# A change to a kernel

A Trainium2 kernel in raw Bass. Each change is traced through the code before it is run; then its result is given, and at the end why.

## The inputs

The reference program's inputs, by name, type and shape:

~~~text
x: float32 [16, 512, 64, 64]
L0_conv_K_w: float32 [49, 512]
L0_conv_K_b: float32 [49]
L0_conv_conv0_w: float32 [512, 512]
L0_conv_conv0_b: float32 [512]
L0_conv_ln_w: float32 [512, 7, 7]
L0_conv_ln_b: float32 [512, 7, 7]
L0_conv_conv1_w: float32 [512, 512]
L0_conv_conv1_b: float32 [512]
L1_conv_weights1: float32 [64, 64, 64, 64]
L1_conv_weights2: float32 [64, 64, 64, 64]
~~~

## The kernel

This version passes the check below. Parts that the changes do not touch are left out, as marked.

~~~python
import numpy as np
from contextlib import ExitStack
import concourse.bass as bass
from concourse import mybir
from concourse.alu_op_type import AluOpType as ALU
F32 = mybir.dt.float32
ACT = mybir.ActivationFunctionType
AX = mybir.AxisListType
P = 128
B, C, H, W = 16, 512, 64, 64
HW = H * W
K = 7
TAPS = K * K
PAD = K // 2
T = C // P
GN_EPS = 1e-5
LN_EPS = 1e-5
GN_CH = 16
EROWS = 8
KBLK = H // EROWS + 1
WP = W + 2 * PAD
ERUN = KBLK * WP
XCH = EROWS * ERUN
COPIES = 4
LOADED = 2
QCH = P // (COPIES * EROWS)
QUADS = P // (QCH * EROWS)
SLOTS = QCH * QUADS
G = C // SLOTS
JQ = 2
BAND = 3 * EROWS - 1
BROW = COPIES * BAND * JQ
WIN = 2 * EROWS * JQ
XR = 4
WR = 4
GH = G // 2
TK = 64
# ... lines 38 to 62 stand in the diff
        def sb(name, shape):
            return ctx.enter_context(nc.sbuf_tensor(name, shape, F32))
        def sem(name):
            return ctx.enter_context(nc.semaphore(name))
        xt = sb("xt", [P, T, HW])
        xp = sb("xp", [P, EROWS, KBLK, WP])
        z = sb("z", [P, HALF])
        e_t = sb("e_t", [P, 2, NB])
        x_t = sb("x_t", [P, 2, C])
        kw = sb("kw", [P, T, TK])
        kws = sb("kws", [P, T, TK])
        kb2 = sb("kb2", [P, 1])
        c0 = sb("c0", [P, T, C])
        c1 = sb("c1", [P, T, C])
        c0b = sb("c0b", [P, T])
        c1b = sb("c1b", [P, T])
        lnw = sb("lnw", [P, T, TAPS])
        lnb = sb("lnb", [P, T, TAPS])
        ident = sb("ident", [P, P])
        group_avg = sb("group_avg", [P, P])
        all_avg = sb("all_avg", [P, P])
        peer = sb("peer", [P, P])
# ... lines 85 to 87 left out
        step_mask = sb("step_mask", [P, G])
# ... lines 89 to 108 left out
        fmask = sb("fmask", [P, T, G])
        bandw = sb("bandw", [P, T, COPIES, BAND, JQ])
        cbias = sb("cbias", [P, G])
        xs = sb("xs", [P, XR, QUADS, ERUN])
        bands = sb("bands", [P, G * QUADS, WIN])
        ws = sb("ws", [P, WR, QUADS, 2, QCH, WIN // 2])
        ch_mask = sb("ch_mask", [P, QCH])
        stage = sb("stage", [P, 2, 2, NB])
        def bank(name):
            return ctx.enter_context(nc.psum_tensor(name, [P, NB], F32))
        conv_ps = [bank("conv_ps0"), bank("conv_ps1")]
        turn_ps = [bank("turn_ps0"), bank("turn_ps1")]
        eturn_ps = bank("eturn_ps")
        taps_ps = bank("taps_ps")
        small_ps = bank("small_ps")
        bias_ps = bank("bias_ps")
        mean_ps, var_ps = small_ps[:, 0:T], small_ps[:, T:2 * T]
        zb_ps, peer_ps, tot_ps = small_ps[:, 8:9], small_ps[:, 10:11], small_ps[:, 12:13]
        lnm_ps, lnv_ps = small_ps[:, 14:15], small_ps[:, 16:17]
        fil_ps = small_ps[:, 32:32 + T * TAPS].rearrange("p (t k) -> p t k", t=T)
        fil2_ps = small_ps[:, 256:256 + T * TAPS].rearrange("p (t k) -> p t k", t=T)
        consts_in = sem("consts_in")
# ... lines 131 to 137 stand in the diff
        xs_in = [sem(f"xs_in{i}") for i in range(XR)]
        xs_clear = sem("xs_clear")
        shifted = sem("shifted")
        step_done = sem("step_done")
        evacuated = sem("evacuated")
        stored = [sem("stored0"), sem("stored1")]
        passed = sem("passed")
        pool_passed = sem("pool_passed")
        sp_passed = sem("sp_passed")
        dve_step = sem("dve_step")
        act_root = sem("act_root")
        act_exp = sem("act_exp")
        act_eturn = sem("act_eturn")
        s_stat = sem("s_stat")
        s_dev = sem("s_dev")
        s_var = sem("s_var")
        s_kws = sem("s_kws")
        s_z = sem("s_z")
        s_zmax = sem("s_zmax")
        s_nzmax = sem("s_nzmax")
        s_rsum = sem("s_rsum")
        s_xt = sem("s_xt")
        s_tapsn = sem("s_tapsn")
        s_fil = sem("s_fil")
        s_fmv = sem("s_fmv")
        s_lndev = sem("s_lndev")
        s_lnvar = sem("s_lnvar")
        s_relu = sem("s_relu")
        s_fmask = sem("s_fmask")
        s_band = sem("s_band")
        cbias_set = sem("cbias_set")
# ... lines 169 to 174 stand in the diff
            if batches > peeled:
                with eng.Fori(0, batches - peeled) as b:
                    body(b)
            for b in range(max(batches - peeled, 0), batches):
                body(b)
        def plan(b):
            if b is None:
                return False, 0
            if isinstance(b, int) and b == batches - 1:
                return True, None
            return True, b + 1
        @block.sync
        def _(sp):
            for dst, src in ((kw, kw_t), (kb2, k_b), (c0, c0_t), (c1, c1_t), (c0b, c0_b), (c1b, c1_b),
                             (lnw, ln_w), (lnb, ln_b), (ident, consts["ident"]), (group_avg, consts["group_avg"]),
                             (all_avg, consts["all_avg"]), (peer, consts["peer"]), (both, consts["both"]),
                             (fold, consts["fold"]), (slot_sel, consts["slot_sel"]), (step_mask, consts["step_mask"]),
                             (ch_mask, consts["ch_mask"])):
                sp.dma_start(dst[:], src).then_inc(consts_in, 16)
            sp.wait_ge(xs_clear, 1)
            def load_bands(b, h):
                if not (isinstance(b, int) and b == 0):
                    sp.wait_ge(expanded, b * (2 * G) - 2 * G + 2 * GH * (h + 1) + 2)
                    sp.sem_inc(sp_passed, 1)
                sp.wait_ge(band_stored, b * (16 * T) + 16 * T)
                sp.sem_inc(sp_passed, 1)
                for j in range(COPIES):
                    for ch in range(QCH):
                        off = (GH * h * SLOTS + ch) * BROW + j * BAND * JQ
                        row = band[b, off:off + WIN]
                        src = bass.AP(row.tensor, row.offset, [[JQ, EROWS], [QCH * BROW, GH * QUADS], [1, WIN]])
                        p0 = (j * QCH + ch) * EROWS
                        sp.dma_start(bands[p0:p0 + EROWS, GH * QUADS * h:GH * QUADS * (h + 1), :], src
                                     ).then_inc(bands_in[h], 16)
            def load_step(b, g):
                sp.wait_ge(step_done, b * G + g + 1)
                img = xpad[b, g * SLOTS * XCH:(g + 1) * SLOTS * XCH].rearrange("(q p w) -> p q w", q=QUADS, w=ERUN)
# ... lines 212 to 218 stand in the diff
                        load_bands(b, 1)
                    if g == BANDS_IN and not last:
                        load_bands(b + 1, 0)
            load_bands(0, 0)
            with sp.Fori(0, batches - 1) as b:
                batch(b, False)
            batch(batches - 1, True)
        @block.gpsimd
# ... lines 227 to 235 stand in the diff
                pool.wait_ge(step_done, b * G + g + 1 + XR - WR)
                for s in range(2):
                    lo = (1 - s) * EROWS * JQ
                    win = bands[:, QUADS * g:QUADS * (g + 1), lo:lo + WIN // 2]
# ... lines 240 to 263 stand in the diff
                        dst = band[b].rearrange("(g s w) -> s g w", g=G, s=SLOTS)[4 * t:4 * t + 4]
                        pool.dma_start(dst, bandw[:, t].rearrange("p j u q -> p (j u q)")).then_inc(band_stored, 16)
# ... lines 266 to 281 stand in the diff
            act.wait_ge(consts_in, NCONST)
# ... lines 283 to 295 stand in the diff
                if g == 0:
                    act.wait_ge(pe_step["cbias"], b + 1)
                    nc.scalar.copy(cbias[:], bias_ps[:, 0:G]).then_inc(cbias_set, 1)
                    act.wait_ge(cbias_set, b + 1)
                if g % 2 == 0:
                    act.wait_ge(stored[s], b * (16 * EROWS * G // 4) + 16 * EROWS * (g // 4) + 16)
                nc.scalar.activation(stage[:, s, g % 2, :], conv_ps[g % 2][:], ACT.Identity,
                                     bias=cbias[:, g:g + 1]).then_inc(evacuated, 1)
                if g % 2:
                    act.wait_ge(evacuated, b * G + g + 1 + 2)
                    img = y_out[b].rearrange("(s g) (k e) w -> e s g k w", g=G, e=EROWS)
                    for e in range(EROWS):
                        act.dma_start(img[e, :, g - 1:g + 1], stage[e::EROWS, s].rearrange("p g (k w) -> p g k w", w=W)
                                      ).then_inc(stored[s], 16)
            def prep_at(b, g):
                if g in XP_AT:
                    pad_copy(b, XP_AT[g])
                if g == ROOT_AT:
                    act.wait_ge(s_var, b + 1)
                    nc.scalar.activation(root[:], var[:], ACT.Sqrt).then_inc(act_root, 1)
                if g == EXP_AT:
                    act.wait_ge(s_nzmax, b + 1)
                    nc.scalar.activation(z[:], z[:], ACT.Exp, bias=nzmax[:, 0:1], accum_out=esum[:, 0:1]).then_inc(act_exp, 1)
                if g in ETURN_AT:
                    r = ETURN_AT.index(g)
                    act.wait_ge(pe_step["eturn"], 4 * b + r + 1)
                    if r >= 2:
                        act.wait_ge(pe_step["taps"], b * 16 + 4 * (r - 1))
                    nc.scalar.copy(e_t[:, r % 2, :], eturn_ps[:]).then_inc(act_eturn, 1)
# ... lines 325 to 327 left out
            def body(b):
                conv, a = plan(b)
                for g in range(G):
                    if conv:
                        evacuate(b, g)
                    if a is not None:
                        prep_at(a, g)
            over_batches(act, body)
            for s in range(2):
                act.wait_ge(stored[s], batches * 16 * EROWS * G // 4 + 16)
        @block.vector
        def _(dve):
            dve.wait_ge(consts_in, NCONST)
            dve.wait_ge(xs_clear, 2)
            v = nc.vector
            n = [0]
            base = [0]
            def done(ins):
                ins.then_inc(dve_step, 1)
                n[0] += 1
            def settle():
                dve.wait_ge(dve_step, base[0] + n[0])
            def shift(b, g):
                half = LOADED * QCH * EROWS
                dve.wait_ge(xs_in[g % XR], b * (16 * LOADED * G // XR) + 16 * LOADED * (g // XR + 1))
                v.tensor_copy(xs[half:2 * half, g % XR, :, 0:ERUN - LOADED], xs[0:half, g % XR, :, LOADED:ERUN]
                              ).then_inc(shifted, 1)
# ... lines 355 to 361 stand in the diff
                dve.sem_inc(passed, 1)
                for t in range(T):
                    done(v.bn_aggr(mv[:, t, :], stats[:, t].rearrange("p i s -> p (i s)")))
                settle()
# ... lines 366 to 372 stand in the diff
                settle()
                done(v.tensor_tensor(dev[:], dev[:], dev[:], ALU.mult))
                settle()
                v.tensor_tensor(dev[:], dev[:], mv[:, :, 1], ALU.add).then_inc(s_dev, 1)
            def group_var(b):
                dve.wait_ge(pe_step["var"], b + 1)
                v.tensor_scalar(var[:], var_ps, GN_EPS, None, ALU.add).then_inc(s_var, 1)
            def group_rstd(b):
                dve.wait_ge(act_root, 2 * b + 1)
                done(v.reciprocal(rstd[:], root[:]))
                settle()
                done(v.tensor_tensor(newt[:], rstd[:], rstd[:], ALU.mult))
                dve.wait_ge(s_var, b + 1)
                settle()
                done(v.tensor_tensor(newt[:], newt[:], var[:], ALU.mult))
                settle()
                done(v.tensor_scalar(newt[:], newt[:], -0.5, 1.5, ALU.mult, ALU.add))
                settle()
                done(v.tensor_tensor(rstd[:], rstd[:], newt[:], ALU.mult))
                settle()
                for t in range(T):
                    done(v.tensor_scalar(kws[:, t, :], kw[:, t, :], rstd[:, t:t + 1], None, ALU.mult))
                settle()
                dve.sem_inc(s_kws, 1)
            def logit_bias(b):
                dve.wait_ge(pe_step["zbias"], b + 1)
                done(v.tensor_tensor(zbias[:], kb2[:], zb_ps, ALU.subtract))
                settle()
            def logits(b, i):
                dve.wait_ge(pe_step["logits"], 4 * b + i + 1)
                v.tensor_scalar(z[:, i * NB:(i + 1) * NB], turn_ps[i % 2][:], zbias[:, 0:1], None, ALU.add).then_inc(s_z, 1)
            def logit_max(b):
                dve.wait_ge(s_z, 4 * b + 4)
                v.tensor_reduce(zmax[:], z[:], AX.X, ALU.max).then_inc(s_zmax, 1)
            def peer_max(b):
                dve.wait_ge(pe_step["peer"], b + 1)
# ... lines 409 to 411 left out
            def total(b):
                dve.wait_ge(pe_step["total"], b + 1)
                v.reciprocal(rsum[:], tot_ps).then_inc(s_rsum, 1)
            def turned(b, k):
                for i in (2 * k, 2 * k + 1):
                    dve.wait_ge(pe_step["xturn"], 32 * b + i + 1)
                    if k:
                        dve.wait_ge(pe_step["taps"], 16 * b + k)
                    v.tensor_copy(x_t[:, i % 2, :], turn_ps[i % 2][:]).then_inc(s_xt, 1)
            def normalise(b):
                dve.wait_ge(pe_step["taps"], 16 * b + 16)
                dve.wait_ge(s_rsum, b + 1)
                v.tensor_scalar(taps_n[:], taps_ps[:], rsum[:, 0:1], None, ALU.mult).then_inc(s_tapsn, 1)
            def taps(b):
                dve.wait_ge(pe_step["fold"], b + 1)
# ... lines 427 to 430 left out
                dve.sem_inc(s_fil, 1)
            def conv0(b):
                dve.wait_ge(pe_step["conv0"], b + 1)
# ... lines 434 to 437 left out
                dve.sem_inc(passed, 1)
                v.bn_aggr(fmv[:], fstat[:]).then_inc(s_fmv, 1)
            def ln_mean(b):
                dve.wait_ge(pe_step["lnm"], b + 1)
# ... lines 442 to 448 left out
            def ln_var(b):
                dve.wait_ge(pe_step["lnv"], b + 1)
# ... lines 451 to 471 left out
            def conv1(b):
                dve.wait_ge(pe_step["conv1"], b + 1)
# ... lines 474 to 482 left out
                rows = fil[:].rearrange("p t (i j) -> p t i j", j=K)
                for j in range(K):
                    done(v.tensor_copy(bandw[:, :, j % COPIES, EROWS + 1:EROWS + 1 + K, j // COPIES], rows[:, :, :, j]))
                settle()
                dve.sem_inc(s_band, 1)
# ... lines 488 to 494 left out
                dve.sem_inc(s_fmask, 1)
            pieces = {f.__name__: f for f in (group_mean, group_var, group_rstd, logit_bias, logit_max, peer_max, total,
# ... lines 497 to 499 left out
            for i in range(16):
                pieces[f"turned{i}"] = lambda b, i=i: turned(b, i)
            chunks = T * HW // NB
            per_step = chunks // (G - STATS_AT)
            def body(b):
                conv, a = plan(b)
                if a is None:
                    more = False
                else:
                    more = not (isinstance(a, int) and a == batches - 1)
                    n[0], base[0] = 0, a * DVE_STEPS + chunks + T
                for g in range(G):
                    if conv and g + AHEAD < G:
                        shift(b, g + AHEAD)
                    elif a is not None and g + AHEAD >= G:
                        shift(a, g + AHEAD - G)
                    if a is not None:
                        for name in DVE_AT.get(g, ()):
                            pieces[name](a)
                    if more and g >= STATS_AT:
                        for i in range(per_step):
                            stats_of(a + 1, per_step * (g - STATS_AT) + i)
                        if g == G - 1:
                            stats_end(a + 1)
                if more:
                    assert n[0] == DVE_STEPS, n
            for i in range(chunks):
                stats_of(0, i)
            stats_end(0)
            over_batches(dve, body, peeled=2)
        @block.tensor
        def _(pe):
# ... lines 532 to 552 stand in the diff
            def var_(b):
                pe.wait_ge(s_dev, b + 1)
                mm(var_ps, group_avg[:], dev[:], start=True, stop=True).then_inc(pe_step["var"], 1)
            def logit_bias(b):
                pe.wait_ge(s_kws, b + 1)
                for h in range(2):
                    for t in range(T):
                        ins = mm(zb_ps[TK * h:TK * h + TK], kws[:, t, :], mean[:, t:t + 1], start=t == 0, stop=t == T - 1)
                ins.then_inc(pe_step["zbias"], 1)
            def logits(b, i):
                if i >= 2:
                    pe.wait_ge(s_z, 4 * b + i - 1)
                else:
                    pe.wait_ge(s_xt, 32 * b)
                for t in range(T):
                    for h in range(2):
                        ins = mm(turn_ps[i % 2][TK * h:TK * h + TK, :], kws[:, t, :],
                                 xt[:, t, HALF * h + NB * i:HALF * h + NB * (i + 1)], start=t == 0, stop=t == T - 1)
                ins.then_inc(pe_step["logits"], 1)
            def peer_max(b):
                pe.wait_ge(s_zmax, b + 1)
                mm(peer_ps, peer[:], zmax[:], start=True, stop=True).then_inc(pe_step["peer"], 1)
            def total(b):
                pe.wait_ge(act_exp, b + 1)
                mm(tot_ps, both[:], esum[:], start=True, stop=True).then_inc(pe_step["total"], 1)
            def gather(b, i):
                if i < 16 and i % 4 == 0:
                    if i:
                        pe.wait_ge(act_eturn, 4 * b + i // 4)
                    for k in range(4):
                        ins = nc.tensor.transpose(eturn_ps[:, k * P:(k + 1) * P], z[:, (i + k) * P:(i + k + 1) * P], ident[:])
                    ins.then_inc(pe_step["eturn"], 1)
                if i < 16:
                    for h in range(2):
                        if i:
                            pe.wait_ge(s_xt, 32 * b + 2 * (i - 1) + h + 1)
                        elif h == 0:
                            pe.wait_ge(s_z, 4 * b + 4)
                        for t in range(T):
                            ins = nc.tensor.transpose(turn_ps[h][:, t * P:(t + 1) * P],
                                                      xt[:, t, HALF * h + P * i:HALF * h + P * (i + 1)], ident[:])
                        ins.then_inc(pe_step["xturn"], 1)
                if i:
# ... lines 596 to 600 left out
                    for h in range(2):
                        pe.wait_ge(s_xt, 32 * b + 2 * k + h + 1)
                        lhs = e_t[:, (k // 4) % 2, (k % 4) * P + TK * h:(k % 4) * P + TK * h + TK]
                        ins = mm(taps_ps[TK * h:TK * h + TK, :], lhs, x_t[:, h, :], start=k == 0, stop=k == 15)
                    ins.then_inc(pe_step["taps"], 1)
            def taps(b):
                pe.wait_ge(s_tapsn, b + 1)
                for t in range(T):
                    ins = mm(fil_ps[:, t, :], taps_n[:, t * P:(t + 1) * P], fold[:], start=t == 0, stop=t == T - 1,
                             skip_group_check=True)
                ins.then_inc(pe_step["fold"], 1)
            def dense(b, weights, src, dst, ready, signal):
                pe.wait_ge(ready, b + 1)
                for o in range(T):
                    for t in range(T):
                        ins = mm(dst[:, o, :], weights[:, t, o * P:(o + 1) * P], src[:, t, :], start=t == 0, stop=t == T - 1)
                ins.then_inc(signal, 1)
            def ln_mean(b):
                pe.wait_ge(s_fmv, b + 1)
                mm(lnm_ps, all_avg[:], fmv[:, 0:1], start=True, stop=True).then_inc(pe_step["lnm"], 1)
            def ln_var(b):
                pe.wait_ge(s_lndev, b + 1)
                mm(lnv_ps, all_avg[:], ln_s[:, 1:2], start=True, stop=True).then_inc(pe_step["lnv"], 1)
            def bias_fold(b):
                pe.wait_ge(s_fmask, b + 1)
                if not (isinstance(b, int) and b == 0):
                    pe.wait_ge(cbias_set, b)
                for t in range(T):
                    ins = mm(bias_ps[:, 0:G], slot_sel[:, t, :], fmask[:, t, :], start=t == 0, stop=t == T - 1)
                ins.then_inc(pe_step["cbias"], 1)
            steps = {"mean": mean_, "var": var_, "logit_bias": logit_bias, "peer_max": peer_max, "total": total,
                     "taps": taps, "ln_mean": ln_mean, "ln_var": ln_var, "bias_fold": bias_fold,
                     "conv0": lambda b: dense(b, c0, fil, fil2_ps, s_fil, pe_step["conv0"]),
                     "conv1": lambda b: dense(b, c1, fil0, fil_ps, s_relu, pe_step["conv1"])}
            for i in range(4):
                steps[f"logits{i}"] = lambda b, i=i: logits(b, i)
            for i in range(17):
                steps[f"gather{i}"] = lambda b, i=i: gather(b, i)
# ... lines 639 to 649 stand in the diff
    i = np.arange(P)
    f = np.float32
    group_avg = (i[:, None] // GN_CH == i[None] // GN_CH).astype(f) / f(GN_CH)
    peer = (i[:, None] == (i[None] + TK) % P).astype(f)
    fold = np.zeros((P, TAPS), f)
    for h in range(2):
        fold[TK * h + np.arange(TAPS), np.arange(TAPS)] = 1
    slot_sel = np.zeros((P, T, P), f)
    for t in range(T):
        slot_sel[:, t, :] = (4 * t + i[:, None] // G == i[None] // EROWS)
    step_mask = (i[:, None] % G == np.arange(G)[None]).astype(f)
    ident = np.eye(P, dtype=f)
    ch_mask = (i[:, None] // EROWS % QCH == np.arange(QCH)[None]).astype(f)
    return {"ch_mask": ch_mask, "ident": ident, "group_avg": group_avg, "all_avg": np.full((P, P), 1 / P, f), "peer": peer,
            "both": ident + peer, "fold": fold, "slot_sel": slot_sel, "step_mask": step_mask}
def layer0_layouts(K_w, K_b, c0_w, c0_b, ln_w, ln_b, c1_w, c1_b):
    def taps(a):
        return a.reshape(*a.shape[:-1], K, K)[..., ::-1, :].reshape(a.shape)
    def rows(a):
        return np.ascontiguousarray(a.reshape(T, P, -1).transpose(1, 0, 2))
    kw_t = np.zeros((C, TK), np.float32)
    kw_t[:, :TAPS] = taps(K_w.T)
    k_b = np.zeros((2, TK), np.float32)
    k_b[:, :TAPS] = taps(K_b)
    return {"kw_t": rows(kw_t), "k_b": k_b.reshape(P, 1), "c0_t": rows(c0_w.T), "c1_t": rows(c1_w.T),
            "c0_b": rows(c0_b)[:, :, 0], "c1_b": rows(c1_b)[:, :, 0],
            "ln_w": rows(taps(ln_w.reshape(C, TAPS))), "ln_b": rows(taps(ln_b.reshape(C, TAPS)))}
FCH = 64
HALFK = H // 2 + 1
SGRP = FCH // GN_CH
RI = 2
SPEC = W * RI
KQ = 16
def forward(nc, y_out, spec, consts, batches):
    with ExitStack() as ctx:
        def sb(name, shape):
            return ctx.enter_context(nc.sbuf_tensor(name, shape, F32))
        def sem(name):
            return ctx.enter_context(nc.semaphore(name))
        img = sb("img", [P, 2, FCH, W])
# ... lines 690 to 702 left out
        h_ps = [ctx.enter_context(nc.psum_tensor(f"h_ps{i}", [P, NB], F32)) for i in range(2)]
        w_ps = [ctx.enter_context(nc.psum_tensor(f"w_ps{i}", [P, NB], F32)) for i in range(2)]
# ... lines 705 to 719 left out
        NW = HALFK // 3
        STEPS = 20
        block = ctx.enter_context(nc.Block())
        def pairs(eng, body):
            with eng.Fori(0, batches // 2) as i:
# ... lines 725 to 727 left out
        def _(sp):
            for dst, src in ((half_avg, consts["half_avg"]), (fh, consts["fh"]), (fw, consts["fw"])):
                sp.dma_start(dst[:], src).then_inc(consts_in, 16)
            def body(b, k, b0):
                sp.wait_ge(img_used, b + 1)
                for blk in range(2):
                    lo = blk * (C - FCH)
                    sp.dma_start(img[FCH * blk:FCH * (blk + 1), k], y_out[b, lo:lo + FCH].rearrange("c h w -> h c w")
# ... lines 736 to 738 left out
        def _(pool):
            def body(b, k, b0):
# ... lines 741 to 743 left out
                pool.sem_inc(spec_free, 1)
            pairs(pool, body)
        @block.vector
        def _(dve):
            v = nc.vector
            counts = []
            def body(b, k, b0):
                n = [0]
                def done(ins):
                    ins.then_inc(dve_step, 1)
# ... lines 754 to 758 left out
                size = GN_CH * W
# ... lines 760 to 763 left out
                dve.sem_inc(passed, 1)
# ... lines 765 to 767 left out
                dve.sem_inc(s_stat, 1)
# ... lines 769 to 792 left out
                for g in range(SGRP):
                    part = flat[:, size * g:size * (g + 1)]
                    v.tensor_scalar(part, part, mean[:, g:g + 1], rstd[:, g:g + 1], ALU.subtract, ALU.mult).then_inc(s_norm, 1)
# ... lines 796 to 802 left out
            dve.sem_inc(xh_done, 2)
            dve.sem_inc(s_norm, 1)
            dve.sem_inc(spec_free, 2)
# ... lines 806 to 808 left out
        def _(act):
            act.sem_inc(zh_done, 2)
            def body(b, k, b0):
                act.wait_ge(s_var, b + 1)
                nc.scalar.activation(root[:], var[:], ACT.Sqrt).then_inc(s_root, 1)
                for i in range(NH):
# ... lines 815 to 817 left out
                    src = h_ps[i % 2][:, 0:4 * 2 * HALFK].rearrange("p (c g k) -> p c g k", c=4, g=2)
                    nc.scalar.copy(zh[:, k, :, 4 * i:4 * i + 4, :].rearrange("p g c k -> p c g k"), src).then_inc(zh_done, 1)
            pairs(act, body)
        @block.tensor
        def _(pe):
            mm = nc.tensor.matmul
            pe.wait_ge(consts_in, 48)
            pe.sem_inc(img_used, 2)
            def body(b, k, b0):
                pe.wait_ge(s_stat, b + 1)
                mm(s_ps[:, 0:SGRP], half_avg[:], mv[:, :, 0], start=True, stop=True).then_inc(pe_mean, 1)
                pe.wait_ge(s_dev, b + 1)
                mm(s_ps[:, SGRP:2 * SGRP], half_avg[:], dev[:], start=True, stop=True).then_inc(pe_var, 1)
                pe.wait_ge(s_norm, b * SGRP + SGRP + 1)
                for i in range(NH):
                    pe.wait_ge(zh_done, b * NH + i + 1)
                    for c in range(4):
                        for r in range(RI):
                            ins = mm(h_ps[i % 2][FCH * r:FCH * r + FCH, 2 * HALFK * c:2 * HALFK * (c + 1)],
                                     img[:, k, 4 * i + c, :], fh[:, r, :], start=True, stop=True)
                    ins.then_inc(h_done, 1)
                pe.wait_ge(h_done, b * NH + NH)
                pe.sem_inc(img_used, 1)
                pe.wait_ge(zh_done, b * NH + NH + 2)
                for i in range(NW):
                    pe.wait_ge(xh_done, b * NW + i + 1)
                    for j in range(3):
                        lhs = zh[:, k].rearrange("p g c k -> p (g c) k")[:, :, 3 * i + j]
                        ins = mm(w_ps[(k * NW + i) % 2][:, SPEC * j:SPEC * (j + 1)], lhs, fw[:], start=True, stop=True)
                    ins.then_inc(w_done, 1)
            pe.sem_inc(w_done, 1)
            pairs(pe, body)
def mix(nc, w1, w2, spec, mixed, cols, consts, batches):
    with ExitStack() as ctx:
        def sb(name, shape):
            return ctx.enter_context(nc.sbuf_tensor(name, shape, F32))
        def sem(name):
            return ctx.enter_context(nc.semaphore(name))
        rows_a = sb("rows_a", [P, 2, FCH, 2 * W])
        rows_b = sb("rows_b", [P, 2, FCH, 2 * W])
        even = sb("even", [P, 2, KQ, 2 * FCH])
        xk = sb("xk", [P, 2, batches, W, RI])
        xr = sb("xr", [P, 2, W, RI, batches])
        yk = sb("yk", [P, W // 4, P])
        yt = sb("yt", [P, batches * P])
        zt = sb("zt", [P, batches * P])
        gw = sb("gw", [P, P])
        m_ps = [ctx.enter_context(nc.psum_tensor(f"m_ps{i}", [P, NB], F32)) for i in range(2)]
# ... lines 866 to 871 left out
        turned = sem("m_turned")
# ... lines 873 to 882 left out
        NC = batches * P // NB
        RB = RI * batches
# ... lines 885 to 891 left out
        def _(sp):
            sp.dma_start(gw[:], consts["gw"]).then_inc(consts_in, 16)
            for blk, w in ((0, w1), (1, w2)):
                sp.dma_start(rows_a[FCH * blk:FCH * (blk + 1), 1, :, 0:W], w[:, :, 0, :]).then_inc(w0_in, 16)
            def load_rows(kx, ring):
                for blk, w in ((0, w1), (1, w2)):
                    part = slice(FCH * blk, FCH * (blk + 1))
                    sp.dma_start(rows_a[part, ring].rearrange("p o (r w) -> p o r w", r=2), w[:, :, bass.ds(kx, 2), :]
                                 ).then_inc(w_in[ring], 16)
                    sp.dma_start(rows_b[part, ring].rearrange("p o (r w) -> p o r w", r=2), w[:, :, bass.ds(H - 1 - kx, 2), :]
# ... lines 902 to 909 left out
            with sp.Fori(0, HALFK // 4 - 1) as i:
                for j in range(4):
# ... lines 912 to 915 left out
                    sp.wait_ge(turned, kx)
                    load_spec(kx + 1, j % 2)
                    sp.wait_ge(y_out, kx * 128)
                    sp.sem_inc(passed, 1)
                    sp.wait_ge(c_done, kx * NC)
                    load_mixed(kx - 1)
            for kx in range(HALFK - 4, HALFK + 1):
# ... lines 923 to 925 left out
                if kx + 1 < HALFK:
                    sp.wait_ge(turned, kx)
                    load_spec(kx + 1, (kx + 1) % 2)
                sp.wait_ge(y_out, kx * 128)
                sp.sem_inc(passed, 1)
# ... lines 931 to 933 left out
        def _(dve):
# ... lines 935 to 937 left out
            def body(kx, par, ring, first):
                a_row, b_row = (0, 1) if first else (1, 0)
                a, bb = rows_a[:, ring], rows_b[:, ring]
                if isinstance(kx, int):
                    dve.wait_ge(w0_in, 32)
                    bb, b_row = a, 0
                elif first:
                    dve.wait_ge(w_in[ring], 16 * (kx - 1 - 2 * ring) + 64)
                a = a[:, :, W * a_row:W * (a_row + 1)]
                bb = bb[:, :, W * b_row:W * (b_row + 1)]
                for i in range(W // KQ):
                    dve.wait_ge(mixed_done, 4 * kx + i + 3)
                    for blk in range(2):
                        part = slice(FCH * blk, FCH * (blk + 1))
                        out = even[part, i % 2, :, FCH * blk:FCH * (blk + 1)].rearrange("p k o -> p o k")
                        top = W - KQ * i
                        if i == 0:
                            v.tensor_tensor(out[:, :, 0:1], a[part, :, 0:1], bb[part, :, 0:1], ALU.add).then_inc(even_parts, 1)
                            v.tensor_tensor(out[:, :, 1:KQ], a[part, :, 1:KQ], bb[part, :, W - KQ + 1:W][:, :, ::-1], ALU.add
                                            ).then_inc(even_parts, 1)
                        else:
                            v.tensor_tensor(out, a[part, :, KQ * i:KQ * (i + 1)], bb[part, :, top - KQ + 1:top + 1][:, :, ::-1],
                                            ALU.add).then_inc(even_parts, 1)
                    dve.wait_ge(even_parts, 10 * kx + 2 * i + 4)
                    dve.sem_inc(even_done, 1)
            frequencies(dve, body)
        @block.scalar
        def _(act):
            act.sem_inc(y_copied, 2)
            act.sem_inc(c_copied, 2)
            def turn(kx, par):
                act.wait_ge(xk_in[par], (kx - par) * 8 + 16)
                act.wait_ge(mixed_done, 4 * kx)
                nc.scalar.copy(xr[:, par], xk[:, par].rearrange("p b k r -> p k r b")).then_inc(turned, 1)
            def mix_out(kx):
                for i in range(4):
# ... lines 974 to 976 left out
                    nc.scalar.copy(yk[:, 4 * i:4 * i + 4].rearrange("p s c -> p (s c)"), m_ps[i % 2][:]
                                   ).then_inc(y_copied, 1)
                act.wait_ge(y_copied, 4 * kx + 4 + 2)
                dst = mixed[kx].rearrange("(s q r) b c -> q r b s c", q=4, r=RI)
                for q in range(4):
                    for r in range(RI):
                        p0 = q * 32 + r * batches
                        act.dma_start(dst[q, r], yk[p0:p0 + batches]).then_inc(y_out, 16)
            def inverse_out(kx):
                for i in range(NC):
# ... lines 987 to 989 left out
                    nc.scalar.copy(zt[:, NB * i:NB * (i + 1)], c_ps[i % 2][:]).then_inc(c_copied, 1)
                act.wait_ge(c_copied, kx * NC + NC + 2)
                dst = cols.rearrange("w r b c -> w r (b c)")
                act.dma_start(dst[:, kx, :], zt[0:W]).then_inc(z_out, 16)
                im = H + (kx > 0) if isinstance(kx, int) and kx in (0, HALFK - 1) else H // 2 + kx
                act.dma_start(dst[:, im, :], zt[W:2 * W]).then_inc(z_out, 16)
# ... lines 996 to 1012 left out
        def _(pe):
            mm = nc.tensor.matmul
            pe.wait_ge(consts_in, 16)
            pe.wait_ge(cleared, 1)
            pe.sem_inc(mixed_done, 4)
            pe.sem_inc(c_done, NC)
            def products(kx, par):
                pe.wait_ge(turned, kx + 1)
                for i in range(4):
                    pe.wait_ge(even_done, 4 * kx + i + 1)
                    pe.wait_ge(y_copied, 4 * kx + i + 1)
                    for s in range(4):
                        for q in range(4):
                            kw = 16 * i + 4 * s + q
                            lhs = xr[:, par, kw].rearrange("p r b -> p (r b)")
                            ins = mm(m_ps[i % 2][32 * q:32 * q + RB, P * s:P * (s + 1)], lhs, even[:, i % 2, kw % KQ, :],
                                     start=True, stop=True)
                    ins.then_inc(mixed_done, 1)
            def inverse(kx):
                pe.wait_ge(yt_in, 16 * kx + 16)
                for i in range(NC):
                    pe.wait_ge(c_copied, kx * NC + i + 1)
                    mm(c_ps[i % 2][:], gw[:], yt[:, NB * i:NB * (i + 1)], start=True, stop=True).then_inc(c_done, 1)
# ... lines 1036 to 1041 left out
def backward(nc, y_out, cols, consts, batches):
    with ExitStack() as ctx:
        def sb(name, shape):
            return ctx.enter_context(nc.sbuf_tensor(name, shape, F32))
        def sem(name):
            return ctx.enter_context(nc.semaphore(name))
        zb = sb("zb", [P, 2, W // 2, P])
        xb = sb("xb", [P, 2, HW])
        gh = sb("gh", [P, P])
        ps = [ctx.enter_context(nc.psum_tensor(f"d_ps{i}", [P, NB], F32)) for i in range(4)]
# ... lines 1052 to 1057 left out
        ND = W // 2 // 4
        block = ctx.enter_context(nc.Block())
        def pairs(eng, body):
            with eng.Fori(0, batches // 2) as i:
# ... lines 1062 to 1064 left out
        def _(sp):
            sp.dma_start(gh[:], consts["gh"]).then_inc(consts_in, 16)
            for k in range(2):
                sp.sem_inc(outs[k], 16)
            def body(b, k, b0):
                src = cols[:, 0:H, b, :].rearrange("(u v) r c -> v r u c", v=2)
                for v in range(2):
                    if v == 0:
                        sp.wait_ge(added, b * ND - ND + 4 + 2 * ND)
                    sp.dma_start(zb[H * v:H * (v + 1), k], src[v]).then_inc(zb_in[k], 16)
                sp.wait_ge(outs[k], b0 * 16 + 16)
                for blk in range(2):
                    lo = blk * (C - FCH)
                    sp.dma_start(xb[FCH * blk:FCH * (blk + 1), k], y_out[b, lo:lo + FCH].rearrange("c h w -> c (h w)")
# ... lines 1079 to 1081 left out
        def _(pe):
            pe.wait_ge(consts_in, 16)
            def body(b, k, b0):
                pe.wait_ge(zb_in[k], b0 * 16 + 32)
                for i in range(ND):
                    pe.wait_ge(added, b * ND + i + 1 + 2 * ND)
                    for j in range(4):
                        ins = nc.tensor.matmul(ps[i % 4][:, P * j:P * (j + 1)], zb[:, k, 4 * i + j, :], gh[:], start=True, stop=True)
                    ins.then_inc(d_done, 1)
            pairs(pe, body)
        @block.vector
        def _(dve):
            dve.sem_inc(added, 4 + 2 * ND)
            def body(b, k, b0):
                dve.wait_ge(xb_in[k], b0 * 16 + 32)
                img = xb[:, k].rearrange("p (h w) -> p w h", w=W)
# ... lines 1098 to 1103 left out
        def _(act):
            def body(b, k, b0):
                act.wait_ge(added, b * ND + ND + 4 + 2 * ND)
                for blk in range(2):
                    lo = blk * (C - FCH)
                    act.dma_start(y_out[b, lo:lo + FCH].rearrange("c h w -> c (h w)"), xb[FCH * blk:FCH * (blk + 1), k]
                                  ).then_inc(outs[k], 16)
            pairs(act, body)
            for k in range(2):
                act.wait_ge(outs[k], 16 * batches + 16)
def layer1_constants():
# ... lines 1115 to 1123 left out
    fw = np.zeros((RI, W, W, RI))
    fw[0, :, :, 0], fw[1, :, :, 0], fw[0, :, :, 1], fw[1, :, :, 1] = cos, sin, -sin, cos
    gw = np.zeros((W, RI, RI, W))
    gw[:, 0, 0], gw[:, 1, 0], gw[:, 0, 1], gw[:, 1, 1] = cos, -sin, sin, cos
    rows = np.zeros((H, H))
    rows[:HALFK] = 2 * cos[:HALFK]
    rows[0] /= 2
    rows[HALFK - 1] /= 2
    rows[HALFK:] = -2 * sin[1:HALFK - 1]
    rows /= 2 * HW
    gh = np.zeros((2, H, 2, H))
    gh[0, :, 0], gh[1, :, 1] = rows, rows
    half = np.zeros((P, P))
    half[:FCH, :FCH] = half[FCH:, FCH:] = 1 / FCH
    return {"half_avg": half.astype(f), "fh": fh.reshape(P, RI, 2 * HALFK).astype(f), "fw": fw.reshape(P, SPEC).astype(f),
            "gw": gw.reshape(P, P).astype(f), "gh": gh.reshape(P, P).astype(f)}
def build(nc, ap, out, consts):
    def scratch(name, shape):
        return nc.dram_tensor(name, shape, F32).ap()
    layer0(nc, ap["x"], out, scratch("xpad", [B, G * SLOTS * XCH]), scratch("band", [B, G * SLOTS * BROW]),
# ... lines 1144 to 1146 left out
    cols = scratch("cols", [W, H + 2, B, P])
# ... lines 1148 to 1150 left out
_OUT = ((B, C, H, W), "float32")
# ... lines 1152 to 1168 left out
~~~

## The check

Each version is built for the chip and then run in the instruction-level simulator with its race detector on. The run must end, and the outputs must be finite and agree with the reference within bounds. A version can fail by a data race, a semaphore race, a deadlock, NaN or inf, wrong values, a read of memory that it has not written, or a refusal by the build. The simulator fills memory that was never written with NaN and refuses most reads of bytes that still belong to an earlier tile. The race detector takes semaphore waits and drains, with what follows from them, as order. Queue order serves between TensorE's matmuls and transposes, except in the row-tile case below; on another engine it does not order a compute instruction's write after an earlier compute instruction's read, whatever the distance. It also counts as data races, when nothing orders them, two engines on one PSUM bank and 32-partition quadrant, reads included; two matmuls from different row tiles of one tiling mode into one bank and quadrant; and two Pool instructions in which different Q7 cores both read or both write the same 16 partitions, the cores being counted from each operand's start partition. A wait on an engine's compute instruction covers its earlier compute instructions. Most reads of SBUF or PSUM bytes last written under another tensor's name are refused, padding included.

## Change 1, to the kernel above

~~~diff
--- before.py
+++ after.py
@@ -38,25 +38,26 @@
 HALF = HW // 2
 NB = 512
 PE_AT = {0: ["mean"], 1: ["var"], 3: ["logit_bias", "logits0"], 4: ["logits1", "logits2"],
-         5: ["logits3"], 7: ["peer_max"], 8: ["total"],
+         5: ["logits3"], 6: ["peer_max"], 8: ["total"],
          18: ["taps"], 19: ["conv0"], 20: ["ln_mean"], 21: ["ln_var"], 23: ["conv1"], 24: ["bias_fold"]}
 for _n in range(9):
-    PE_AT.setdefault(9 + _n, []).extend([f"gather{2 * _n}"] + ([f"gather{2 * _n + 1}"] if _n < 8 else []))
+    PE_AT.setdefault(9 + _n, [])[:0] = ([f"gather{2 * _n}"] + ([f"gather{2 * _n + 1}"] if _n < 8 else []))
 DVE_AT = {0: ["group_mean"], 1: ["group_var"], 2: ["group_rstd"], 3: ["logit_bias", "logits0"],
-          4: ["logits1", "logits2"], 5: ["logits3", "logit_max"], 7: ["peer_max"], 8: ["total"],
+          4: ["logits1", "logits2"], 5: ["logits3", "logit_max"], 6: ["peer_max"],
           17: ["normalise"], 18: ["taps"], 19: ["conv0"], 20: ["ln_mean"], 21: ["ln_var"], 22: ["ln_relu"],
           23: ["conv1"]}
 for _n in range(8):
-    DVE_AT[9 + _n] = [f"turned{2 * _n}", f"turned{2 * _n + 1}"]
+    DVE_AT[9 + _n] = ["total"] * (_n == 0) + [f"turned{2 * _n}", f"turned{2 * _n + 1}"]
 STATS_AT = 24
-XP_AT = {1: 0, 5: 1, 9: 2, 13: 3}
+XP_AT = {1 + 2 * u: u for u in range(2 * T)}
 EXP_AT = 7
 ROOT_AT, LN_ROOT_AT = 1, 21
-BORDER_AT = {3: 0, 6: 1, 10: 2, 14: 3}
-IMAGE_AT = 17
+BORDER_AT = {4 + 2 * u: u for u in range(2 * T)}
+IMAGE_AT = 18
 BAND_AT = 25
 BANDS_IN = 28
 AHEAD = 2
+EXPAND_AHEAD = 3
 ETURN_AT = [9, 11, 13, 15]
 def layer0(nc, x_in, y_out, xpad, band, kw_t, k_b, c0_t, c0_b, c1_t, c1_b, ln_w, ln_b, consts, batches):
     with ExitStack() as ctx:
@@ -131,7 +132,7 @@
         x_in_s = [sem(f"x_loaded{t}") for t in range(T)]
         x_padded = sem("x_padded")
         pads_set = sem("pads_set")
-        xp_stored = sem("xp_stored")
+        xp_stored = [sem("xp_stored0"), sem("xp_stored1")]
         band_stored = sem("band_stored")
         bands_in = [sem("bands_in0"), sem("bands_in1")]
         expanded = sem("expanded")
@@ -169,6 +170,7 @@
         pe_step = {n: sem("pe_" + n) for n in ("mean", "var", "zbias", "logits", "peer", "total", "eturn",
                                                 "xturn", "taps", "fold", "conv0", "lnm", "lnv", "conv1", "cbias")}
         NCONST = 16 * 17
+        RIMS = 7
         block = ctx.enter_context(nc.Block())
         def over_batches(eng, body, peeled=1):
             body(None)
@@ -212,7 +214,8 @@
                 for j in range(LOADED):
                     sp.dma_start(xs[32 * j:32 * j + 32, g % XR, :, 0:ERUN - j], img[:, :, j:ERUN]).then_inc(xs_in[g % XR], 16)
             def batch(b, last):
-                sp.wait_ge(xp_stored, b * (16 * T) + 16 * T)
+                for half in range(2):
+                    sp.wait_ge(xp_stored[half], b * (16 * T) + 16 * T)
                 for g in range(G):
                     load_step(b, g)
                     if g == XR - 1:
@@ -227,9 +230,10 @@
         def _(pool):
             nc.gpsimd.memset(xs[:], 0.0).then_inc(xs_clear, 1)
             nc.gpsimd.memset(bandw[:], 0.0).then_inc(xs_clear, 1)
-            def load_image(b):
-                for t in range(T):
-                    pool.dma_start(xt[:, t, :], x_in[b, t * P:(t + 1) * P].rearrange("c h w -> c (h w)")).then_inc(x_in_s[t], 16)
+            def load_image(b, u):
+                t, part = u // 2, slice(HALF * (u % 2), HALF * (u % 2) + HALF)
+                pool.dma_start(xt[:, t, part], x_in[b, t * P:(t + 1) * P].rearrange("c h w -> c (h w)")[:, part]
+                               ).then_inc(x_in_s[t], 16)
             def expand(b, g):
                 if g % GH == 0:
                     pool.wait_ge(bands_in[g // GH], b * (16 * COPIES * QCH) + 16 * COPIES * QCH)
@@ -240,24 +244,32 @@
                     nc.gpsimd.tensor_tensor(ws[:, g % WR, :, s], win.unsqueeze(2).broadcast_to([P, QUADS, QCH, WIN // 2]),
                                             ch_mask[:].unsqueeze(1).unsqueeze(3).broadcast_to([P, QUADS, QCH, WIN // 2]),
                                             ALU.mult).then_inc(expanded, 1)
-            def border(b, t):
+            def border(b, u):
+                t, half = divmod(u, 2)
                 pool.wait_ge(s_kws, b + 1)
-                pool.wait_ge(xp_stored, b * (16 * T) + 16 * t)
-                pool.sem_inc(pool_passed, 1)
-                for rim in (xp[:, :, :, 0:PAD], xp[:, :, :, WP - PAD:WP],
-                            xp[:, EROWS - PAD:EROWS, 0, PAD:WP - PAD], xp[:, 0:EROWS - PAD, KBLK - 1, PAD:WP - PAD]):
+                if u >= 2:
+                    pool.wait_ge(xp_stored[half], b * (16 * T) + 16 * t)
+                    pool.sem_inc(pool_passed, 1)
+                lo = 4 * half
+                rims = [xp[:, lo:lo + 4, :, 0:PAD], xp[:, lo:lo + 4, :, WP - PAD:WP]]
+                if half == 0:
+                    rims += [xp[:, 0:4, KBLK - 1, PAD:WP - PAD]]
+                else:
+                    rims += [xp[:, EROWS - PAD:EROWS, 0, PAD:WP - PAD], xp[:, 4:EROWS - PAD, KBLK - 1, PAD:WP - PAD]]
+                for rim in rims:
                     nc.gpsimd.tensor_scalar(rim, rim, 0.0, mean[:, t:t + 1], ALU.mult, ALU.add).then_inc(pads_set, 1)
-                pool.wait_ge(x_padded, b * T + t + 1)
-                pool.wait_ge(pads_set, b * 4 * T + 4 * t + 4 + 1)
-                dst = xpad[b].rearrange("(g s w) -> s g w", g=G, s=SLOTS)[4 * t:4 * t + 4]
-                pool.dma_start(dst, xp[:].rearrange("p e k w -> p (e k w)")).then_inc(xp_stored, 16)
+                pool.wait_ge(x_padded, b * (2 * T) + u + 1)
+                pool.wait_ge(pads_set, b * (RIMS * T) + RIMS * t + (RIMS if half else 3) + 1)
+                dst = xpad[b].rearrange("(g s h w) -> h s g w", g=G, s=SLOTS, h=2)[half, 4 * t:4 * t + 4]
+                pool.dma_start(dst, xp[:, lo:lo + 4].rearrange("p e k w -> p (e k w)")).then_inc(xp_stored[half], 16)
             def prep_at(b, g):
                 if g in BORDER_AT:
                     border(b, BORDER_AT[g])
-                if g == IMAGE_AT and not (isinstance(b, int) and b == batches - 1):
-                    pool.wait_ge(pe_step["xturn"], 32 * b + 32)
-                    pool.wait_ge(x_padded, b * T + T)
-                    load_image(b + 1)
+                if IMAGE_AT <= g < IMAGE_AT + 2 * T and not (isinstance(b, int) and b == batches - 1):
+                    if g == IMAGE_AT:
+                        pool.wait_ge(pe_step["xturn"], 32 * b + 32)
+                        pool.wait_ge(x_padded, b * (2 * T) + 2 * T)
+                    load_image(b + 1, g - IMAGE_AT)
                 if g == BAND_AT:
                     pool.wait_ge(s_band, b + 1)
                     for t in range(T):
@@ -266,16 +278,17 @@
             def body(b):
                 conv, a = plan(b)
                 for g in range(G):
-                    if conv and g + AHEAD < G:
-                        expand(b, g + AHEAD)
-                    elif a is not None and g + AHEAD >= G:
-                        expand(a, g + AHEAD - G)
+                    if conv and g + EXPAND_AHEAD < G:
+                        expand(b, g + EXPAND_AHEAD)
+                    elif a is not None and g + EXPAND_AHEAD >= G:
+                        expand(a, g + EXPAND_AHEAD - G)
                     if a is not None:
                         prep_at(a, g)
             pool.sem_inc(expanded, 2)
             nc.gpsimd.memset(xp[:], 0.0).then_inc(pads_set, 1)
             pool.wait_ge(pads_set, 1)
-            load_image(0)
+            for u in range(2 * T):
+                load_image(0, u)
             over_batches(pool, body, peeled=2)
         @block.scalar
         def _(act):
@@ -283,13 +296,17 @@
             act.sem_inc(evacuated, 2)
             for s in range(2):
                 act.sem_inc(stored[s], 16)
-            def pad_copy(b, t):
-                act.wait_ge(x_in_s[t], b * 16 + 16)
-                act.wait_ge(xp_stored, b * (16 * T) + 16 * t)
+            def pad_copy(b, u):
+                t, half = divmod(u, 2)
+                act.wait_ge(x_in_s[t], b * 32 + 32)
+                if u >= 2 or not (isinstance(b, int) and b == 0):
+                    act.wait_ge(xp_stored[half], b * (16 * T) + 16 * t)
                 src = xt[:, t, :].rearrange("p (k h w) -> p h k w", h=EROWS, w=W)
-                low = EROWS - PAD
-                nc.scalar.copy(xp[:, 0:low, 0:KBLK - 1, PAD:PAD + W], src[:, 0:low][:, ::-1])
-                nc.scalar.copy(xp[:, low:EROWS, 1:KBLK, PAD:PAD + W], src[:, low:EROWS][:, ::-1]).then_inc(x_padded, 1)
+                for lo, hi, k in ((0, 4, 0),) if half == 0 else ((4, EROWS - PAD, 0), (EROWS - PAD, EROWS, 1)):
+                    rows = src[:, 0:EROWS - PAD] if k == 0 else src[:, EROWS - PAD:EROWS]
+                    rows = rows[:, ::-1][:, lo - (EROWS - PAD) * k:hi - (EROWS - PAD) * k]
+                    ins = nc.scalar.copy(xp[:, lo:hi, k:k + KBLK - 1, PAD:PAD + W], rows)
+                ins.then_inc(x_padded, 1)
             def evacuate(b, g):
                 s = (g // 2) % 2
                 act.wait_ge(step_done, b * G + g + 1 + XR)
@@ -355,7 +372,7 @@
             def stats_of(b, i):
                 t, k = divmod(i, HW // NB)
                 if k == 0:
-                    dve.wait_ge(x_in_s[t], b * 16 + 16)
+                    dve.wait_ge(x_in_s[t], b * 32 + 32)
                 done(v.bn_stats(stats[:, t, k, :], xt[:, t, k * NB:(k + 1) * NB]))
             def stats_end(b):
                 settle()
@@ -366,7 +383,7 @@
                 dve.sem_inc(s_stat, 1)
             def group_mean(b):
                 dve.wait_ge(pe_step["mean"], b + 1)
-                dve.wait_ge(pads_set, 4 * T * b + 1)
+                dve.wait_ge(pads_set, RIMS * T * b + 1)
                 done(v.tensor_copy(mean[:], mean_ps))
                 settle()
                 done(v.tensor_tensor(dev[:], mv[:, :, 0], mean[:], ALU.subtract))
@@ -532,21 +549,20 @@
             mm = nc.tensor.matmul
             pe.wait_ge(consts_in, NCONST)
             pe.sem_inc(step_done, XR)
-            def conv_step(b, g):
-                pe.wait_ge(shifted, b * G + g + 1)
-                pe.wait_ge(expanded, b * (2 * G) + 2 * g + 2 + 2)
-                pe.wait_ge(evacuated, b * G + g + 1)
+            def conv_step(b, g, s):
+                if s == 0:
+                    pe.wait_ge(shifted, b * G + g + 1)
+                    pe.wait_ge(expanded, b * (2 * G) + 2 * g + 2 + 2)
+                    pe.wait_ge(evacuated, b * G + g + 1)
                 out = conv_ps[g % 2]
-                n = 0
-                for s in range(2):
-                    for jq in range(JQ):
-                        for q in range(QUADS):
-                            lhs = ws[:, g % WR, q, s].rearrange("p c (e q) -> p (c e) q", q=JQ)[:, :, jq]
-                            rhs = xs[:, g % XR, q, :].rearrange("p (k w) -> p k w", w=WP)[
-                                :, s:s + KBLK - 1, COPIES * jq:COPIES * jq + W]
-                            ins = mm(out[32 * q:32 * q + 32, :], lhs, rhs, start=n < QUADS, stop=n >= 12)
-                            n += 1
-                ins.then_inc(step_done, 1)
+                for jq in range(JQ):
+                    for q in range(QUADS):
+                        lhs = ws[:, g % WR, q, s].rearrange("p c (e q) -> p (c e) q", q=JQ)[:, :, jq]
+                        rhs = xs[:, g % XR, q, :].rearrange("p (k w) -> p k w", w=WP)[
+                            :, s:s + KBLK - 1, COPIES * jq:COPIES * jq + W]
+                        ins = mm(out[32 * q:32 * q + 32, :], lhs, rhs, start=s == 0 and jq == 0, stop=s == 1 and jq == JQ - 1)
+                if s == 1:
+                    ins.then_inc(step_done, 1)
             def mean_(b):
                 pe.wait_ge(s_stat, b + 1)
                 mm(mean_ps, group_avg[:], mv[:, :, 0], start=True, stop=True).then_inc(pe_step["mean"], 1)
@@ -639,11 +655,15 @@
             def body(b):
                 conv, a = plan(b)
                 for g in range(G):
+                    work = PE_AT.get(g, ()) if a is not None else ()
                     if conv:
-                        conv_step(b, g)
-                    if a is not None:
-                        for name in PE_AT.get(g, ()):
-                            steps[name](a)
+                        conv_step(b, g, 0)
+                    for name in work[:-1]:
+                        steps[name](a)
+                    if conv:
+                        conv_step(b, g, 1)
+                    for name in work[-1:]:
+                        steps[name](a)
             over_batches(pe, body)
 DVE_STEPS = 84
 def layer0_constants():
~~~

### Trace

1. Hunks in order.
 - Tables: `peer_max` goes to 6, DVE `total` to 9, gathers are prepended. Image halves become units `u` 0..7: ACT at 1+2u, Pool border at 4+2u, image loads at 18..25. `EXPAND_AHEAD = 3`.
 - `xp_stored` becomes a pair; `RIMS = 7`; SP waits on both halves.
 - `load_image`, `border`, `prep_at`, Pool `body` work per half of `xt` and `xp`.
 - ACT `pad_copy` works per half.
 - DVE waits become `b * 32 + 32` and `RIMS * T * b + 1`.
 - PE `conv_step` is split at `s`, with other PE work between the halves.

2. Constants: QCH=4, QUADS=4, SLOTS=16, G=32, T=4, KBLK=9, WP=70, ERUN=630, XCH=5040. No tensor grows; one semaphore is added.

3. Is the xpad layout kept? `"(g s h w) -> h s g w"` with h=2 cuts 5040 into 2520, which is four `e` rows of 630. The source `xp[:, lo:lo + 4]` gives [128, 2520] against [4, 32, 2520]. Rows 0..3 go to h=0 and 4..7 to h=1, as in the full store.

4. Do the ACT copies hold the same rows? Formerly xp[0:5] took source rows 4,3,2,1,0 and xp[5:8] took 7,6,5 one block later. Half 0 takes reversed[0:4], rows 4..1. Half 1 takes reversed[4:5], row 0, then with k=1 `lo - 5 : hi - 5` = 0:3 of rows 7,6,5. The shapes are [P,4,8,64], [P,1,8,64] and [P,3,8,64] on both sides. One `then_inc` on the last copy covers the earlier ones.

5. Are the rims complete? Half 0: left, right, and rows 0..3 of block 8: 3 instructions. Half 1: left, right, rows 5..7 of block 0, row 4 of block 8: 4 instructions. The sum is 7 = `RIMS`. For b=0, t=0, half 0 the wait is 3+1 = 4 (memset plus 3); half 1 is 8; the last, t=3 half 1, is 29. `group_mean` for b=1 waits 29, so every Pool reader of `mean` is done. Rims and ACT's interior are disjoint bytes.

6. Border 0 and 1 no longer wait on `xp_stored`. For b≥1, can a rim overwrite bytes that the store of b-1 still reads? Before `border(b,0)` at g=4, Pool has run `expand(b-1, 7)`, which waits `step_done` (b-1)*32+8, four steps of b-1 beyond the initial 4. Those steps wait `shifted`, which waits `xs_in`, whose loads SP issues after both `xp_stored[half]` reach 64(b-1)+64. The chain of semaphores orders it. Pool's own earlier rims were waited through `pads_set`.

7. For b=0 ACT skips the wait for u=0 and 1. What orders it after Pool's memset of `xp`? `pool.wait_ge(pads_set, 1)` precedes `load_image(0, u)`, and ACT waits `x_in_s[0]` ≥ 32. That serves. For b≥1 ACT waits 64b, and for u≥2 16t more: u=4 waits 32, two stores of half 0.

8. Two loads share `x_in_s[t]`. The DMA page of the Trainium skill warns that an intermediate count of a shared semaphore does not identify which bytes landed. Here every wait is for 32b+32, the total of both loads, and the next batch's increments come only after `xturn` 32b+32 and `x_padded` 8b+8. The last load of a tile therefore cannot be hidden by a later batch. DVE's statistics of b precede `s_kws`, which precedes the transposes.

9. Is there at most one store in flight per `xp_stored[half]`? Border u≥2 waits 64b+16t for that half first, so yes. SP's 64b+64 wait is passed before batch b+1 adds, by the chain of step 6.

10. `ws` slots: expand(g+3) writes slot (g-1)%4. Its wait `b*32 + (g+3) + 1` with the initial 4 asks for steps through g-1, the last user of that slot. At g=29..31 it expands a's 0..2; `bands_in[0]` comes from SP's `load_bands(b + 1, 0)` after load_step 28, whose `band_stored` comes from Pool g=25. Pool waiting at 29 withholds nothing from steps 29..31, whose expansions were done at 26..28.

11. Deadlock from PE work inside a step. ACT at g needs step g finished (`evacuate`), so anything in `work[:-1]` at g must not need ACT's work at g. Two-entry lists stand at 3, 4 and 9..16.
 - 3: `logit_bias` needs `s_kws` (DVE 2, ACT 1).
 - 4: `logits1` needs only `s_xt`.
 - 9: `gather0` needs `s_z`; z is final because `total` waited `act_exp`. `gather1`, whose taps use ACT's eturn copy at 9, is last.
 - 11: `gather4` waits `act_eturn` 1, made by ACT at 9; `gather5`, k=4, is last. 13 and 15 go alike: `gather8` needs ACT 11, `gather12` ACT 13. ACT's r=2 needs 4 taps, which `gather4` gives; r=3 needs 8, from `gather8`.
 Any wait inside lines 596 to 600 is not printed, but likely concerns k = i-1.

12. DVE side: iteration g opens with shift(g+2), whose load needs steps through g-2. `gather2` at 10 needs `turned1` from DVE 9, which needs `gather1`'s tap. `gather4` at 11 needs `turned3` from DVE 10, whose shift needs steps through 8. No ring closes. DVE `total` at 9 needs PE `total` at 8 and ACT exp at 7; shift(11) goes first.

13. Pool and ACT: `border(u)` at 4+2u needs `pad_copy(u)` at ACT 1+2u; `pad_copy(u)` needs the store of `border(u-2)` at Pool 2u, which needs only step 2u-1. For u=2: ACT 5, Pool 4. DVE statistics at 24 need loads issued at 18 and 19; t=3 at 30 needs loads at 24 and 25.

14. PSUM between the conv halves. `start=s == 0 and jq == 0` and `stop=s == 1 and jq == JQ - 1` give the same flags as n<4 and n≥12. The PSUM page says that a first matmul clears bits only in its own bank and quadrants; the inserted work writes turn, eturn, taps and small banks, never `conv_ps`. ACT reads the bank only after `step_done`, attached to the last matmul of half 1.

15. small_ps: DVE reads `peer_ps` at 6; the next PE write there, `total`, waits `act_exp`, which waits `s_nzmax`. DVE reads `tot_ps` at 9; the next write, `taps`, waits `s_tapsn`, later on DVE. Both orders hold, and `DVE_STEPS` counts are unmoved.

16. Weighing: no fault has been found. The riskiest access is the unguarded rim write of border 0 and 1 into `xp`; SP's wait on both `xp_stored[half]`, carried through `xs_in`, `shifted` and `step_done`, closes it. The residual risk lies in unprinted lines and in slicing a reversed view. The forecast is a pass.

Verdict before the run: it passes the check (chance of passing: 86 in 100).

### Result

The version passed the check.

## Why change 1 passed

A near version failed with a semaphore race:

~~~text
SemaphoreRace: Activation (I-1613) waits for semaphore $107 xp_stored >= 16, which can be met by Pool (I-840) (incremented it to 16) and also by Pool (I-848) (incremented it to 32): on hardware the wait may pass after either.
~~~

From that version to this one (the hunks that bear on the fault; 2 others are left out):

~~~diff
--- before.py
+++ after.py
@@ -133,5 +133,5 @@
         x_padded = sem("x_padded")
         pads_set = sem("pads_set")
-        xp_stored = sem("xp_stored")
+        xp_stored = [sem("xp_stored0"), sem("xp_stored1")]
         band_stored = sem("band_stored")
         bands_in = [sem("bands_in0"), sem("bands_in1")]
@@ -215,5 +215,6 @@
                     sp.dma_start(xs[32 * j:32 * j + 32, g % XR, :, 0:ERUN - j], img[:, :, j:ERUN]).then_inc(xs_in[g % XR], 16)
             def batch(b, last):
-                sp.wait_ge(xp_stored, b * (32 * T) + 32 * T)
+                for half in range(2):
+                    sp.wait_ge(xp_stored[half], b * (16 * T) + 16 * T)
                 for g in range(G):
                     load_step(b, g)
@@ -248,5 +249,5 @@
                 pool.wait_ge(s_kws, b + 1)
                 if u >= 2:
-                    pool.wait_ge(xp_stored, b * (32 * T) + 16 * (u - 1))
+                    pool.wait_ge(xp_stored[half], b * (16 * T) + 16 * t)
                     pool.sem_inc(pool_passed, 1)
                 lo = 4 * half
@@ -261,5 +262,5 @@
                 pool.wait_ge(pads_set, b * (RIMS * T) + RIMS * t + (RIMS if half else 3) + 1)
                 dst = xpad[b].rearrange("(g s h w) -> h s g w", g=G, s=SLOTS, h=2)[half, 4 * t:4 * t + 4]
-                pool.dma_start(dst, xp[:, lo:lo + 4].rearrange("p e k w -> p (e k w)")).then_inc(xp_stored, 16)
+                pool.dma_start(dst, xp[:, lo:lo + 4].rearrange("p e k w -> p (e k w)")).then_inc(xp_stored[half], 16)
             def prep_at(b, g):
                 if g in BORDER_AT:
@@ -299,8 +300,6 @@
                 t, half = divmod(u, 2)
                 act.wait_ge(x_in_s[t], b * 32 + 32)
-                if u >= 2:
-                    act.wait_ge(xp_stored, b * (32 * T) + 16 * (u - 1))
-                elif not (isinstance(b, int) and b == 0):
-                    act.wait_ge(xp_stored, b * (32 * T))
+                if u >= 2 or not (isinstance(b, int) and b == 0):
+                    act.wait_ge(xp_stored[half], b * (16 * T) + 16 * t)
                 src = xt[:, t, :].rearrange("p (k h w) -> p h k w", h=EROWS, w=W)
                 for lo, hi, k in ((0, 4, 0),) if half == 0 else ((4, EROWS - PAD, 0), (EROWS - PAD, EROWS, 1)):
~~~

The change cuts each store of `xp` in two, so two stores from the Pool queue can be in flight together. The place most easily broken is how their completion is counted.

In the near version both halves increment one `xp_stored`. ACT's `act.wait_ge(xp_stored, b * (32 * T) + 16 * (u - 1))` at u=2, b=0 asks for 16, meaning that half 0 has been stored. The half 1 store adds 16 to the same semaphore, and its border (u < 2) waits for no earlier store. The message says that 16 can be met by I-840 or by I-848, likely those two stores. ACT could then overwrite rows 0 to 3 while their store still reads them.

The passing version increments `xp_stored[half]`, and ACT waits `b * (16 * T) + 16 * t` on its own half. The next store of that half is issued only after `pool.wait_ge(xp_stored[half], b * (16 * T) + 16 * t)`, so each semaphore has one store in flight and a value names one store. Across batches, SP's waits on both halves close it.

The rule comes from the message; the DMA page of the Trainium skill agrees: one semaphore per in-flight slot, because completions of a later DMA can fill the count.

The trace in hindsight. Step 9 decided it: one store in flight per half, with SP's wait carrying it over batches. Step 6 closes the unguarded first borders soundly.

Step 13 is false in "needs only step 2u-1". `border(u-2)` stands at Pool g = 4+2(u-2) = 2u, after an expand of 2u+3 whose wait is for step 2u-1. But that border also waits for `pad_copy(u-2)`, for `s_kws` and, for u-2 ≥ 2, for an earlier store. Those are all earlier work, so no ring forms.

Step 11 rested partly on the unprinted gather lines. The pass settles that doubt and the one about slicing a reversed view in the simulator; nothing about a chip is shown.

To carry over. When one DMA store is split into two that can be in flight together, check that every store which a wait on their semaphore does not count has its increment ordered after that wait or after the increments that the wait counts, for instance by a semaphore per half with each store issued after that half's previous one was waited for.
